# DLRM tower: two more tables looked up by one-hot matmul for the later row tiles, a shared schedule of passes over the row banks, and the first constants loaded from the scalar queue

A Trainium2 kernel in raw Bass, reviewed for correctness before it was run.

## The reference

~~~python
import numpy as np
import jax
import jax.numpy as jnp
def _softmax(x, axis=-1):
    return jax.nn.softmax(x, axis=axis)
def _gelu(x):
    return jax.nn.gelu(x, approximate=True)
def _silu(x):
    return jax.nn.silu(x)
def _sigmoid(x):
    return jax.nn.sigmoid(x)
def _layernorm(x, axis=-1, eps=1e-05):
    m = jnp.mean(x, axis=axis, keepdims=True)
    v = jnp.var(x, axis=axis, keepdims=True)
    return (x - m) / jnp.sqrt(v + eps)
def _scatter_add(tgt, idx, src, axis=0):
    return tgt.at[idx].add(src)
def _segment_sum(src, seg, n):
    return jax.ops.segment_sum(src, seg, n)
kernel_name = 'mk_dlrm_tower_d1_rec_r8_26dd7d'
def setup_inputs(seed: int=0):
    np.random.seed(seed)
    _w = jnp.asarray
    def _rec_inputs():
        import jax
        import jax.numpy as jnp
        _tk = jax.random.key(seed)
        ids = jnp.stack([jax.random.randint(jax.random.fold_in(_tk, 200 + f), (512,), 0, v, jnp.int32) for f, v in enumerate([1250, 1250, 12500, 1000, 1000, 1250, 125000, 1250, 1000, 1250, 1000, 1000, 1250, 12500, 1000, 1250, 12500, 1000, 12500, 1000, 1000, 12500, 12500, 12500, 1000, 1000])], axis=1)
        tbl_0 = 0.05 * jax.random.normal(jax.random.fold_in(_tk, 500 + 0), (1250, 128), jnp.float32)
        tbl_1 = 0.05 * jax.random.normal(jax.random.fold_in(_tk, 500 + 1), (1250, 128), jnp.float32)
        tbl_2 = 0.05 * jax.random.normal(jax.random.fold_in(_tk, 500 + 2), (12500, 128), jnp.float32)
        tbl_3 = 0.05 * jax.random.normal(jax.random.fold_in(_tk, 500 + 3), (1000, 128), jnp.float32)
        tbl_4 = 0.05 * jax.random.normal(jax.random.fold_in(_tk, 500 + 4), (1000, 128), jnp.float32)
        tbl_5 = 0.05 * jax.random.normal(jax.random.fold_in(_tk, 500 + 5), (1250, 128), jnp.float32)
        tbl_6 = 0.05 * jax.random.normal(jax.random.fold_in(_tk, 500 + 6), (125000, 128), jnp.float32)
        tbl_7 = 0.05 * jax.random.normal(jax.random.fold_in(_tk, 500 + 7), (1250, 128), jnp.float32)
        tbl_8 = 0.05 * jax.random.normal(jax.random.fold_in(_tk, 500 + 8), (1000, 128), jnp.float32)
        tbl_9 = 0.05 * jax.random.normal(jax.random.fold_in(_tk, 500 + 9), (1250, 128), jnp.float32)
        tbl_10 = 0.05 * jax.random.normal(jax.random.fold_in(_tk, 500 + 10), (1000, 128), jnp.float32)
        tbl_11 = 0.05 * jax.random.normal(jax.random.fold_in(_tk, 500 + 11), (1000, 128), jnp.float32)
        tbl_12 = 0.05 * jax.random.normal(jax.random.fold_in(_tk, 500 + 12), (1250, 128), jnp.float32)
        tbl_13 = 0.05 * jax.random.normal(jax.random.fold_in(_tk, 500 + 13), (12500, 128), jnp.float32)
        tbl_14 = 0.05 * jax.random.normal(jax.random.fold_in(_tk, 500 + 14), (1000, 128), jnp.float32)
        tbl_15 = 0.05 * jax.random.normal(jax.random.fold_in(_tk, 500 + 15), (1250, 128), jnp.float32)
        tbl_16 = 0.05 * jax.random.normal(jax.random.fold_in(_tk, 500 + 16), (12500, 128), jnp.float32)
        tbl_17 = 0.05 * jax.random.normal(jax.random.fold_in(_tk, 500 + 17), (1000, 128), jnp.float32)
        tbl_18 = 0.05 * jax.random.normal(jax.random.fold_in(_tk, 500 + 18), (12500, 128), jnp.float32)
        tbl_19 = 0.05 * jax.random.normal(jax.random.fold_in(_tk, 500 + 19), (1000, 128), jnp.float32)
        tbl_20 = 0.05 * jax.random.normal(jax.random.fold_in(_tk, 500 + 20), (1000, 128), jnp.float32)
        tbl_21 = 0.05 * jax.random.normal(jax.random.fold_in(_tk, 500 + 21), (12500, 128), jnp.float32)
        tbl_22 = 0.05 * jax.random.normal(jax.random.fold_in(_tk, 500 + 22), (12500, 128), jnp.float32)
        tbl_23 = 0.05 * jax.random.normal(jax.random.fold_in(_tk, 500 + 23), (12500, 128), jnp.float32)
        tbl_24 = 0.05 * jax.random.normal(jax.random.fold_in(_tk, 500 + 24), (1000, 128), jnp.float32)
        tbl_25 = 0.05 * jax.random.normal(jax.random.fold_in(_tk, 500 + 25), (1000, 128), jnp.float32)
        _rk = jax.random.fold_in(_tk, 7)
        r_dense_features = -0.000520686 + 1.00062 * jax.random.normal(jax.random.fold_in(_rk, 101), (512, 128), jnp.float32)
        W_top1 = 0.0405887 * jax.random.normal(jax.random.fold_in(_tk, 801), (607, 512), jnp.float32)
        W_top2 = 0.0441942 * jax.random.normal(jax.random.fold_in(_tk, 802), (512, 256), jnp.float32)
        W_top3 = 0.0625 * jax.random.normal(jax.random.fold_in(_tk, 803), (256, 1), jnp.float32)
        b_top1 = jnp.zeros((512,), jnp.float32)
        b_top2 = jnp.zeros((256,), jnp.float32)
        return (r_dense_features, ids, tbl_0, tbl_1, tbl_2, tbl_3, tbl_4, tbl_5, tbl_6, tbl_7, tbl_8, tbl_9, tbl_10, tbl_11, tbl_12, tbl_13, tbl_14, tbl_15, tbl_16, tbl_17, tbl_18, tbl_19, tbl_20, tbl_21, tbl_22, tbl_23, tbl_24, tbl_25, W_top1, b_top1, W_top2, b_top2, W_top3)
    r_dense_features, ids, tbl_0, tbl_1, tbl_2, tbl_3, tbl_4, tbl_5, tbl_6, tbl_7, tbl_8, tbl_9, tbl_10, tbl_11, tbl_12, tbl_13, tbl_14, tbl_15, tbl_16, tbl_17, tbl_18, tbl_19, tbl_20, tbl_21, tbl_22, tbl_23, tbl_24, tbl_25, W_top1, b_top1, W_top2, b_top2, W_top3 = _rec_inputs()
    def _L0_rec_setup():
        import jax, jax.numpy as jnp
        import numpy as np
        F = 26
        N = F + 1
        _TRIU_I, _TRIU_J = np.triu_indices(N, k=1)
        key = jax.random.key(seed)
        k1, k2 = jax.random.split(key)
        B, D = (2048, 128)
        dense_features = jax.random.normal(k1, (B, D), dtype=jnp.float32)
        sparse_features = jax.random.normal(k2, (B, F, D), dtype=jnp.float32)
        return {'dense_features': dense_features, 'sparse_features': sparse_features}
    _L0_rec_all = _L0_rec_setup()
    _L0_rec_in = {k: v for k, v in _L0_rec_all.items() if k in ()}
    del _L0_rec_all
    return {'r_dense_features': r_dense_features, 'ids': ids, 'tbl_0': tbl_0, 'tbl_1': tbl_1, 'tbl_2': tbl_2, 'tbl_3': tbl_3, 'tbl_4': tbl_4, 'tbl_5': tbl_5, 'tbl_6': tbl_6, 'tbl_7': tbl_7, 'tbl_8': tbl_8, 'tbl_9': tbl_9, 'tbl_10': tbl_10, 'tbl_11': tbl_11, 'tbl_12': tbl_12, 'tbl_13': tbl_13, 'tbl_14': tbl_14, 'tbl_15': tbl_15, 'tbl_16': tbl_16, 'tbl_17': tbl_17, 'tbl_18': tbl_18, 'tbl_19': tbl_19, 'tbl_20': tbl_20, 'tbl_21': tbl_21, 'tbl_22': tbl_22, 'tbl_23': tbl_23, 'tbl_24': tbl_24, 'tbl_25': tbl_25, 'W_top1': W_top1, 'b_top1': b_top1, 'W_top2': W_top2, 'b_top2': b_top2, 'W_top3': W_top3}
def reference(r_dense_features, ids, tbl_0, tbl_1, tbl_2, tbl_3, tbl_4, tbl_5, tbl_6, tbl_7, tbl_8, tbl_9, tbl_10, tbl_11, tbl_12, tbl_13, tbl_14, tbl_15, tbl_16, tbl_17, tbl_18, tbl_19, tbl_20, tbl_21, tbl_22, tbl_23, tbl_24, tbl_25, W_top1, b_top1, W_top2, b_top2, W_top3):
    import jax
    import jax.numpy as jnp
    def _L0_rec_ref(dense_features, sparse_features):
        import jax, jax.numpy as jnp
        import numpy as np
        F = 26
        N = F + 1
        _TRIU_I, _TRIU_J = np.triu_indices(N, k=1)
        combined = jnp.concatenate([dense_features[:, None, :], sparse_features], axis=1)
        interactions = jnp.einsum('bnd,bmd->bnm', combined, combined)
        interactions_flat = interactions[:, _TRIU_I, _TRIU_J]
        return jnp.concatenate([dense_features, interactions_flat], axis=1)
    e = jnp.stack([tbl_0[ids[:, 0]], tbl_1[ids[:, 1]], tbl_2[ids[:, 2]], tbl_3[ids[:, 3]], tbl_4[ids[:, 4]], tbl_5[ids[:, 5]], tbl_6[ids[:, 6]], tbl_7[ids[:, 7]], tbl_8[ids[:, 8]], tbl_9[ids[:, 9]], tbl_10[ids[:, 10]], tbl_11[ids[:, 11]], tbl_12[ids[:, 12]], tbl_13[ids[:, 13]], tbl_14[ids[:, 14]], tbl_15[ids[:, 15]], tbl_16[ids[:, 16]], tbl_17[ids[:, 17]], tbl_18[ids[:, 18]], tbl_19[ids[:, 19]], tbl_20[ids[:, 20]], tbl_21[ids[:, 21]], tbl_22[ids[:, 22]], tbl_23[ids[:, 23]], tbl_24[ids[:, 24]], tbl_25[ids[:, 25]]], axis=1)
    z = _L0_rec_ref(r_dense_features, e)
    z = z.reshape(z.shape[0], -1)
    h = jnp.concatenate([z, r_dense_features], axis=1)
    h = jnp.maximum(h @ W_top1 + b_top1, 0.0)
    h = jnp.maximum(h @ W_top2 + b_top2, 0.0)
    y = h @ W_top3
    return y
_drawn_inputs = setup_inputs
def setup_inputs(seed=0):
    import zlib
    import numpy as np
    out = dict(_drawn_inputs(seed))
    spreads = {'b_top1': (0.0, 0.1), 'b_top2': (0.0, 0.1)}
    factors = {}
    for name, (base, spread) in spreads.items():
        noise = np.random.default_rng([zlib.crc32(name.encode()), seed]).standard_normal(out[name].shape)
        drawn = base * np.exp(spread * noise) if base else spread * noise
        out[name] = jnp.asarray(drawn.astype(out[name].dtype))
    for name, factor in factors.items():
        out[name] = (out[name] * factor).astype(out[name].dtype)
    return out
~~~

## The kernel before

This version passed the check below.

~~~python
from contextlib import ExitStack
import numpy as np
import concourse.bass as bass
from concourse import mybir
ALU = mybir.AluOpType
ACT = mybir.ActivationFunctionType
F32 = mybir.dt.float32
F32R = mybir.dt.float32r
I32 = mybir.dt.int32
P = 128
B = 512
D = 128
F = 26
N = F + 1
NPAD = 32
TILES = B // P
BANK = 512
H1, H2 = 512, 256
M1, M2 = H1 // P, H2 // P
ONEHOT_TABLES = [4, 10, 11, 19, 20, 24, 25, 3, 8]
LOOKUP_FROM = [0] * 8 + [2 * P]
V = 1000
CH = 8
VP = V // CH
VP_A = VP // 16 * 16
NOH = len(ONEHOT_TABLES)
TABLE_RING = 4
WORK_RING = 2
ROWS_RING = 3
def is_gathered(f, t):
    return f not in ONEHOT_TABLES or t * P < LOOKUP_FROM[ONEHOT_TABLES.index(f)]
GATHERED = [f for f in range(F) if is_gathered(f, 0)]
SOURCES = [[0] + [f + 1 for f in GATHERED if is_gathered(f, t)] for t in range(TILES)]
GROUPS = [[s[i:i + 4] for i in range(0, len(s), 4)] for s in SOURCES]
GPT = len(GROUPS[0])
assert all(len(g) == GPT for g in GROUPS)
NG = GPT * TILES
HIGH, LOW = PARTS = range(2)
TRI = 3
TRIANGLE = []
_at = 0
for _i in range(0, N, TRI):
    TRIANGLE.append((_i, N - 1 - _i, _at))
    _at += TRI * (N - 1 - _i)
ZC = -(-_at // P)
ZUSED = _at
def runs(features):
    out = []
    for slot, n in enumerate(features):
        if out and out[-1][1] + out[-1][2] == n:
            out[-1][2] += 1
        else:
            out.append([slot, n, 1])
    return out
def weight_rows():
    first_row = [D + sum(N - 1 - a for a in range(i)) for i in range(N)]
    out = []
    for i, length, at in TRIANGLE:
        for u in range(TRI):
            row, z, left = first_row[i + u], at + u * length, N - 1 - (i + u)
            if out and out[-1][0] + out[-1][2] == row and out[-1][1] + out[-1][2] == z:
                out[-1][2] += left
            elif left > 0:
                out.append([row, z, left])
    cut = []
    for row, z, left in out:
        while left:
            k = min(left, P - z % P)
            cut.append((row, z, k))
            row, z, left = row + k, z + k, left - k
    return cut
def build(nc, dense, ids, ids_by_table, tables, w1, b1, w2, b2, w3, constants, out):
    with ExitStack() as ctx:
        def sb(name, shape, dt):
            return ctx.enter_context(nc.sbuf_tensor(name, shape, dt))
        def sem(name):
            return ctx.enter_context(nc.semaphore(name))
        consts = sb("consts", [P, P + CH], F32)
        ident, row_id = consts[:, 0:P], consts[:, P:P + CH]
        ids_sb = sb("ids_sb", [P, TILES, F], I32)
        dense_sb = sb("dense_sb", [P, TILES, D], F32)
        rows_sb = sb("rows_sb", [P, ROWS_RING, len(GATHERED), D], F32)
        xt = sb("xt", [P, B, NPAD], F32)
        table_sb = sb("table_sb", [VP, TABLE_RING, CH * D], F32)
        parts_sb = [sb(f"part{i}_sb", [VP, WORK_RING, CH * D], F32R) for i in PARTS]
        idrow = sb("idrow", [P, TABLE_RING, B], I32)
        onehot = sb("onehot", [VP, WORK_RING, CH, B], F32R)
        zz = sb("zz", [P, N + 1, NPAD], F32)
        z = sb("z", [P, ZC * P], F32)
        zt = sb("zt", [P, 2, ZC, P], F32)
        h1 = sb("h1", [P, 2, M1, P], F32)
        h2 = sb("h2", [P, 2, M2, P], F32)
        w1z = sb("w1z", [P, ZC, H1], F32)
        w1d = sb("w1d", [P, 3, H1], F32)
        w2_sb = sb("w2_sb", [P, M1, H2], F32)
        w3_sb = sb("w3_sb", [P, M2], F32)
        b1_sb = sb("b1_sb", [P, M1], F32)
        b2_sb = sb("b2_sb", [P, M2], F32)
        y_sb = sb("y_sb", [1, B], F32)
        def bank(name, banks=1):
            return ctx.enter_context(nc.psum_tensor(name, [P, banks, BANK], F32))
        ps_a = bank("ps_a", 2)
        ps_rows = bank("ps_rows", 2)
        ps_gram = bank("ps_gram", 2)
        ps_z = bank("ps_z")
        ps_h2 = bank("ps_h2")
        SPB = P // 4 // 2
        ids_landed = sem("ids_landed")
        consts_landed = sem("consts_landed")
        dense_landed = sem("dense_landed")
        w1d_landed = sem("w1d_landed")
        w1z_landed = sem("w1z_landed")
        layers_landed = sem("layers_landed")
        idrow_landed = [sem(f"idrow_landed{i}") for i in range(TABLE_RING)]
        table_landed = [sem(f"table_landed{i}") for i in range(TABLE_RING)]
        group_landed = [sem(f"group_landed{g}") for g in range(NG)]
        w1z_zeroed = sem("w1z_zeroed")
        pads_zeroed = sem("pads_zeroed")
        w1d_summed = sem("w1d_summed")
        onehot_ready = sem("onehot_ready")
        part_ready = [sem(f"part{i}_ready") for i in PARTS]
        lookup_done = sem("lookup_done")
        lookup_copied = sem("lookup_copied")
        group_turned = sem("group_turned")
        group_copied = sem("group_copied")
        gram_done = sem("gram_done")
        blocks_turned = sem("blocks_turned")
        triangle_packed = sem("triangle_packed")
        z_turned = sem("z_turned")
        z_copied = sem("z_copied")
        h1_done = sem("h1_done")
        h1_low_ready = sem("h1_low_ready")
        h1_high_ready = sem("h1_high_ready")
        h2_done = sem("h2_done")
        h2_ready = sem("h2_ready")
        y_done = sem("y_done")
        y_copied = sem("y_copied")
        stored = sem("stored")
        def diagonal(i, length):
            flat, step = zz[:, :, :].rearrange("p m n -> p (m n)"), NPAD + 1
            first = i * step + 1
            return flat[:, first:first + TRI * step].rearrange("p (r l) -> p r l", r=TRI)[:, :, 0:length]
        W1Z = weight_rows()
        TURNED = [[10, 11], [12, 13, 14, 15], [16, 17, 18], [19]]
        block = ctx.enter_context(nc.Block())
        @block.sync
        def _(sp):
            def load_table(h):
                s, f = h % TABLE_RING, ONEHOT_TABLES[h]
                if h >= TABLE_RING:
                    sp.wait_ge(lookup_done, h - TABLE_RING + 1)
                sp.dma_start(idrow[:, s, :], ids_by_table[f:f + 1, :].to_broadcast([P, B])).then_inc(idrow_landed[s], 16)
                rows = tables[f].rearrange("(p c) d -> p (c d)", c=CH)
                sp.dma_start(table_sb[0:VP_A, s, :], rows[0:VP_A, :]).then_inc(table_landed[s], 16)
                sp.dma_start(table_sb[VP_A:VP, s, :], rows[VP_A:VP, :]).then_inc(table_landed[s], 16)
            sp.dma_start(ids_sb[:, :, :], ids.rearrange("(t p) f -> p t f", p=P)).then_inc(ids_landed, 16)
            sp.dma_start(consts[:, :], constants).then_inc(consts_landed, 16)
            load_table(0)
            sp.dma_start(dense_sb[:, :, :], dense.rearrange("(t p) d -> p t d", p=P)).then_inc(dense_landed, 16)
            for h in range(1, TABLE_RING):
                load_table(h)
            sp.dma_start(w1d[:, 0, :], w1[0:D, :]).then_inc(w1d_landed, 16)
            sp.dma_start(w1d[:, 1, :], w1[w1.shape[0] - D:, :]).then_inc(w1d_landed, 16)
            sp.wait_ge(w1z_zeroed, 1)
            for row, at, count in W1Z:
                sp.dma_start(w1z[at % P:at % P + count, at // P, :], w1[row:row + count, :]).then_inc(w1z_landed, 16)
            for h in range(TABLE_RING, NOH):
                load_table(h)
            sp.dma_start(w2_sb[:, :, :], w2.rearrange("(m p) n -> p m n", p=P)).then_inc(layers_landed, 16)
            with nc.allow_non_contiguous_dma(reason="biases and the last layer's weights: a value per partition"):
                sp.dma_start(w3_sb[:, :], w3.rearrange("(m p) o -> p (m o)", p=P)).then_inc(layers_landed, 16)
                sp.dma_start(b1_sb[:, :], b1.rearrange("(m p) -> p m", p=P)).then_inc(layers_landed, 16)
                sp.dma_start(b2_sb[:, :], b2.rearrange("(m p) -> p m", p=P)).then_inc(layers_landed, 16)
            sp.wait_ge(y_copied, TILES)
            sp.dma_start(out.rearrange("b o -> o b"), y_sb[:, :]).then_inc(stored, 16)
            sp.wait_ge(stored, 16)
        @block.gpsimd
        def _(pool):
            pool.wait_ge(ids_landed, 16)
            for t in range(TILES):
                if t >= ROWS_RING:
                    pool.wait_ge(group_turned, GPT * (t - ROWS_RING + 1))
                for q, features in enumerate(GROUPS[t]):
                    for n in features:
                        if n > 0:
                            f = n - 1
                            pool.indirect_dma_start(
                                rows_sb[:, t % ROWS_RING, GATHERED.index(f), :], None, tables[f],
                                bass.IndirectOffsetOnAxis(ids_sb[:, t, f:f + 1], 0),
                            ).then_inc(group_landed[GPT * t + q], 16)
        @block.tensor
        def _(pe):
            def lookup(h, parts=PARTS):
                w, lo = h % WORK_RING, LOOKUP_FROM[h]
                if HIGH in parts and h >= 2:
                    pe.wait_ge(lookup_copied, h - 1)
                for part in parts:
                    pe.wait_ge(part_ready[part], h + 1)
                    for c in range(CH):
                        if part == HIGH:
                            pe.wait_ge(onehot_ready, CH * h + c + 1)
                        last = pe.matmul(ps_a[:, h % 2, lo:], parts_sb[part][:, w, c * D:(c + 1) * D],
                                         onehot[:, w, c, lo:], start=(part == HIGH and c == 0),
                                         stop=(part == LOW and c == CH - 1))
                if LOW in parts:
                    last.then_inc(lookup_done, 1)
            def turn_group(g):
                t, features = g // GPT, GROUPS[g // GPT][g % GPT]
                if g >= 2:
                    pe.wait_ge(group_copied, g - 1)
                if g == 0:
                    pe.wait_ge(consts_landed, 16)
                if 0 in features:
                    pe.wait_ge(dense_landed, 16)
                pe.wait_ge(group_landed[g], 16 * sum(n > 0 for n in features))
                for slot, n in enumerate(features):
                    src = rows_sb[:, t % ROWS_RING, GATHERED.index(n - 1), :] if n else dense_sb[:, t, :]
                    last = pe.transpose(ps_rows[:, g % 2, slot * P:(slot + 1) * P], src, ident)
                last.then_inc(group_turned, 1)
            def gram(t, quarter):
                if quarter == 0:
                    pe.wait_ge(group_copied, GPT * (t + 1))
                    pe.wait_ge(lookup_copied, sum(lo < (t + 1) * P for lo in LOOKUP_FROM))
                    pe.wait_ge(pads_zeroed, t + 1)
                    if t:
                        pe.wait_ge(blocks_turned, t)
                for b in range(quarter * 8, quarter * 8 + 8):
                    k, s = b // SPB, b % SPB
                    for j in range(4):
                        x = xt[:, t * P + 32 * j + b, :]
                        last = pe.matmul(ps_gram[32 * j:32 * j + 32, k, s * N:(s + 1) * N], x, x[:, 0:N],
                                         start=True, stop=True)
                if quarter == 3:
                    last.then_inc(gram_done, 1)
            def turn_z(t):
                pe.wait_ge(triangle_packed, t + 1 if t < TILES - 1 else t + 2)
                if t:
                    pe.wait_ge(z_copied, t)
                for c in range(ZC):
                    last = pe.transpose(ps_z[:, 0, c * P:(c + 1) * P], z[:, c * P:(c + 1) * P], ident)
                last.then_inc(z_turned, 1)
            def layer1_dense(t):
                if t == 0:
                    pe.wait_ge(w1d_summed, 1)
                    pe.wait_ge(lookup_copied, NOH)
                else:
                    pe.wait_ge(h1_low_ready, t)
                    pe.wait_ge(h1_high_ready, t)
                for m in range(M1):
                    pe.matmul(ps_a[:, m // 2, (m % 2) * P:(m % 2 + 1) * P], w1d[:, 2, m * P:(m + 1) * P],
                              xt[:, t * P:(t + 1) * P, 0], start=(m % 2 == 0), stop=False, skip_group_check=True)
            def layer1_pairs(t, k):
                if k == 0:
                    if t == 0:
                        pe.wait_ge(w1z_landed, 16 * len(W1Z))
                    pe.wait_ge(z_copied, t + 1)
                for m in range(2 * k, 2 * k + 2):
                    for c in range(ZC):
                        last = pe.matmul(ps_a[:, k, (m % 2) * P:(m % 2 + 1) * P], w1z[:, c, m * P:(m + 1) * P],
                                         zt[:, t % 2, c, :], start=False, stop=(c == ZC - 1), skip_group_check=True)
                last.then_inc(h1_done, 1)
            def layer2(t, half):
                if half == 0:
                    pe.wait_ge(layers_landed, 64)
                    if t:
                        pe.wait_ge(y_copied, t)
                pe.wait_ge(h1_high_ready if half else h1_low_ready, t + 1)
                for k in range(half * M1 // 2, (half + 1) * M1 // 2):
                    for m in range(M2):
                        last = pe.matmul(ps_h2[:, 0, m * P:(m + 1) * P], w2_sb[:, k, m * P:(m + 1) * P], h1[:, t % 2, k, :],
                                         start=(k == 0 and m == 0), stop=(k == M1 - 1), skip_group_check=True)
                if half:
                    last.then_inc(h2_done, 1)
            def layer3(t):
                pe.wait_ge(h2_ready, t + 1)
                for k in range(M2):
                    last = pe.matmul(ps_h2[0:1, 0, H2:H2 + P], w3_sb[:, k:k + 1], h2[:, t % 2, k, :],
                                     start=(k == 0), stop=(k == M2 - 1))
                last.then_inc(y_done, 1)
            for h in range(NOH - 1):
                lookup(h)
                turn_group(h)
            for g in range(NOH - 1, 2 * GPT):
                turn_group(g)
            gram(0, 0)
            for q, part in enumerate(PARTS):
                lookup(NOH - 1, [part])
                gram(0, q + 1)
            for g in TURNED[0]:
                turn_group(g)
            gram(0, 3)
            layer1_dense(0)
            for t in range(TILES):
                turn_z(t)
                if t + 1 < TILES:
                    turned = list(TURNED[t + 1])
                    if t + 2 == TILES:
                        turn_group(turned.pop(0))
                    gram(t + 1, 0)
                    layer1_pairs(t, 0)
                    gram(t + 1, 1)
                    if turned:
                        turn_group(turned.pop(0))
                    layer1_pairs(t, 1)
                    gram(t + 1, 2)
                    if turned:
                        turn_group(turned.pop(0))
                    layer2(t, 0)
                    if t + 2 < TILES:
                        layer2(t, 1)
                        gram(t + 1, 3)
                    else:
                        gram(t + 1, 3)
                        layer2(t, 1)
                    layer3(t)
                    for g in turned:
                        turn_group(g)
                    layer1_dense(t + 1)
                else:
                    layer1_pairs(t, 0)
                    layer1_pairs(t, 1)
                    layer2(t, 0)
                    layer2(t, 1)
                    layer3(t)
        BY_VECTOR = [len(TRIANGLE)] * (TILES - 1) + [len(TRIANGLE) - 4]
        @block.vector
        def _(dve):
            def zero_pads(t):
                dve.memset(xt[:, t * P:(t + 1) * P, N:NPAD], 0.0).then_inc(pads_zeroed, 1)
            dve.memset(w1z[:, :, :], 0.0).then_inc(w1z_zeroed, 1)
            zero_pads(0)
            dve.wait_ge(consts_landed, 16)
            for h in range(NOH):
                s, w = h % TABLE_RING, h % WORK_RING
                dve.wait_ge(idrow_landed[s], 16 * (h // TABLE_RING + 1))
                if h >= WORK_RING:
                    dve.wait_ge(lookup_done, h - WORK_RING + 1)
                for c in range(CH):
                    dve.tensor_scalar(onehot[:, w, c, LOOKUP_FROM[h]:], idrow[0:VP, s, LOOKUP_FROM[h]:],
                                      row_id[0:VP, c:c + 1], None, ALU.is_equal).then_inc(onehot_ready, 1)
                dve.wait_ge(part_ready[HIGH], h + 1)
                dve.tensor_tensor(parts_sb[LOW][:, w, :], table_sb[:, s, :], parts_sb[HIGH][:, w, :].bitcast(F32),
                                  ALU.subtract).then_inc(part_ready[LOW], 1)
            dve.memset(z[:, ZUSED:], 0.0)
            dve.wait_ge(w1d_landed, 32)
            dve.tensor_tensor(w1d[:, 2, :], w1d[:, 0, :], w1d[:, 1, :], ALU.add).then_inc(w1d_summed, 1)
            for t in range(1, TILES):
                zero_pads(t)
            for t in range(TILES):
                dve.wait_ge(gram_done, t + 1)
                if t:
                    dve.wait_ge(triangle_packed, t)
                dve.transpose(zz[:, 0:N, :], ps_gram[:, :, 0:SPB * N].rearrange("p k (s m) -> p m k s", m=N)) \
                   .then_inc(blocks_turned, 1)
                dve.wait_ge(blocks_turned, t + 1)
                if t:
                    dve.wait_ge(z_turned, t)
                for i, length, at in TRIANGLE[:BY_VECTOR[t]]:
                    last = dve.tensor_copy(
                        z[:, at:at + TRI * length].rearrange("p (r l) -> p r l", r=TRI),
                        diagonal(i, length))
                last.then_inc(triangle_packed, 1)
                dve.wait_ge(h1_done, 2 * (t + 1))
                if t == 0:
                    dve.wait_ge(layers_landed, 64)
                if t >= 2:
                    dve.wait_ge(h2_done, t - 1)
                for m in range(M1 // 2, M1):
                    last = dve.tensor_scalar(h1[:, t % 2, m, :], ps_a[:, 1, (m % 2) * P:(m % 2 + 1) * P],
                                             b1_sb[:, m:m + 1], 0.0, ALU.add, ALU.max)
                last.then_inc(h1_high_ready, 1)
        @block.scalar
        def _(act):
            def round_table(h):
                s, w = h % TABLE_RING, h % WORK_RING
                act.wait_ge(table_landed[s], 32 * (h // TABLE_RING + 1))
                if h >= WORK_RING:
                    act.wait_ge(lookup_done, h - WORK_RING + 1)
                act.copy(parts_sb[HIGH][:, w, :], table_sb[:, s, :]).then_inc(part_ready[HIGH], 1)
            def copy_lookup(h):
                act.wait_ge(lookup_done, h + 1)
                lo = LOOKUP_FROM[h]
                act.copy(xt[:, lo:, ONEHOT_TABLES[h] + 1], ps_a[:, h % 2, lo:]).then_inc(lookup_copied, 1)
            def copy_group(g):
                t = g // GPT
                act.wait_ge(group_turned, g + 1)
                for slot, n, count in runs(GROUPS[t][g % GPT]):
                    last = act.copy(
                        xt[:, t * P:(t + 1) * P, n:n + count],
                        ps_rows[:, g % 2, slot * P:(slot + count) * P].rearrange("p (n b) -> p b n", n=count))
                last.then_inc(group_copied, 1)
            def pack_triangle(t):
                act.wait_ge(blocks_turned, t + 1)
                if t:
                    act.wait_ge(z_turned, t)
                for i, length, at in TRIANGLE[BY_VECTOR[t]:]:
                    last = act.copy(z[:, at:at + TRI * length].rearrange("p (r l) -> p r l", r=TRI),
                                    diagonal(i, length))
                last.then_inc(triangle_packed, 1)
            def copy_z(t):
                act.wait_ge(z_turned, t + 1)
                if t >= 2:
                    act.wait_ge(h1_done, 2 * (t - 1))
                act.copy(zt[:, t % 2, :, :], ps_z[:, 0, 0:ZC * P].rearrange("p (c b) -> p c b", c=ZC)).then_inc(z_copied, 1)
            def relu1_low(t):
                act.wait_ge(h1_done, 2 * t + 1)
                if t == 0:
                    act.wait_ge(layers_landed, 64)
                if t >= 2:
                    act.wait_ge(h2_done, t - 1)
                for m in range(M1 // 2):
                    last = act.activation(h1[:, t % 2, m, :], ps_a[:, 0, m * P:(m + 1) * P], ACT.Relu, bias=b1_sb[:, m:m + 1])
                last.then_inc(h1_low_ready, 1)
            def relu2(t):
                act.wait_ge(h2_done, t + 1)
                if t >= 2:
                    act.wait_ge(y_done, t - 1)
                for m in range(M2):
                    last = act.activation(h2[:, t % 2, m, :], ps_h2[:, 0, m * P:(m + 1) * P], ACT.Relu, bias=b2_sb[:, m:m + 1])
                last.then_inc(h2_ready, 1)
            def copy_y(t):
                act.wait_ge(y_done, t + 1)
                act.copy(y_sb[:, t * P:(t + 1) * P], ps_h2[0:1, 0, H2:H2 + P]).then_inc(y_copied, 1)
            for h in range(WORK_RING):
                round_table(h)
            for h in range(NOH - 1):
                copy_lookup(h)
                if h + WORK_RING < NOH:
                    round_table(h + WORK_RING)
                copy_group(h)
            for g in range(NOH - 1, 2 * GPT):
                copy_group(g)
            copy_lookup(NOH - 1)
            for g in TURNED[0]:
                copy_group(g)
            for t in range(TILES):
                if BY_VECTOR[t] < len(TRIANGLE):
                    pack_triangle(t)
                copy_z(t)
                turned = list(TURNED[t + 1]) if t + 1 < TILES else []
                if t + 2 == TILES:
                    copy_group(turned.pop(0))
                relu1_low(t)
                if turned:
                    copy_group(turned.pop(0))
                if turned:
                    copy_group(turned.pop(0))
                relu2(t)
                copy_y(t)
                for g in turned:
                    copy_group(g)
_INPUTS = ["r_dense_features", "ids"] + [f"tbl_{f}" for f in range(F)] + ["W_top1", "b_top1", "W_top2", "b_top2", "W_top3"]
def kernel(**inputs):
    import concourse.bacc as bacc
    from concourse.bass_utils import run_bass_kernel_spmd
    nc = bacc.Bacc("TRN2", target_bir_lowering=False, num_devices=1)
    arrays = {name: np.ascontiguousarray(inputs[name]) for name in _INPUTS}
    arrays["ids_by_table"] = np.ascontiguousarray(np.asarray(inputs["ids"]).T)
    constants = np.zeros((P, P + CH), np.float32)
    constants[:, 0:P] = np.eye(P, dtype=np.float32)
    constants[:, P:] = np.arange(P * CH, dtype=np.float32).reshape(P, CH)
    arrays["constants"] = constants
    a = {name: nc.dram_tensor(name, x.shape, mybir.dt.from_np(x.dtype), kind="ExternalInput").ap()
         for name, x in arrays.items()}
    out = nc.dram_tensor("y", (B, 1), F32, kind="ExternalOutput").ap()
    build(nc, a["r_dense_features"], a["ids"], a["ids_by_table"], [a[f"tbl_{f}"] for f in range(F)],
          a["W_top1"], a["b_top1"], a["W_top2"], a["b_top2"], a["W_top3"], a["constants"], out)
    result = run_bass_kernel_spmd(nc, [arrays], core_ids=[0])
    return result.results[0]["y"]
~~~

## The change

The change moves tables 14 and 17 from row gathers to one-hot matmul lookups for the tiles that come late enough, and lets table 8's lookup start at tile 1. This shortens the gathers to 19 groups. The two new lookups run inside the main loop and share `ps_rows` with the transposed groups, with one list, `PASSES`, fixing the order, the bank parity and the `pass_copied` counts. The identity and the row numbers become separate tensors. The scalar queue loads the row numbers and the first table's ids, so that the first one-hot can begin sooner.

~~~diff
--- before.py
+++ after.py
@@ -16,10 +16,11 @@
 TILES = B // P
 BANK = 512
 H1, H2 = 512, 256
 M1, M2 = H1 // P, H2 // P
-ONEHOT_TABLES = [4, 10, 11, 19, 20, 24, 25, 3, 8]
-LOOKUP_FROM = [0] * 8 + [2 * P]
+ONEHOT_TABLES = [4, 10, 11, 19, 20, 24, 25, 3, 8, 14, 17]
+LOOKUP_FROM = [0] * 8 + [P, 2 * P, 3 * P]
+EARLY = 9
 V = 1000
 CH = 8
 VP = V // CH
 VP_A = VP // 16 * 16
@@ -30,12 +31,22 @@
 def is_gathered(f, t):
     return f not in ONEHOT_TABLES or t * P < LOOKUP_FROM[ONEHOT_TABLES.index(f)]
 GATHERED = [f for f in range(F) if is_gathered(f, 0)]
 SOURCES = [[0] + [f + 1 for f in GATHERED if is_gathered(f, t)] for t in range(TILES)]
-GROUPS = [[s[i:i + 4] for i in range(0, len(s), 4)] for s in SOURCES]
-GPT = len(GROUPS[0])
-assert all(len(g) == GPT for g in GROUPS)
-NG = GPT * TILES
+GROUPS = [(t, s[i:i + 4]) for t, s in enumerate(SOURCES) for i in range(0, len(s), 4)]
+BEFORE_LOOP = [10]
+AT_START = [[11], [15], [18], []]
+LATE = [9, 10, None, None]
+AT_END = [[12, 13, 14], [16, 17], [], []]
+FIRST_GROUPS = sum(t < 2 for t, _ in GROUPS)
+PASSES = [("rows", g) for g in list(range(FIRST_GROUPS)) + BEFORE_LOOP]
+for _t in range(TILES):
+    PASSES += [("rows", g) for g in AT_START[_t]]
+    PASSES += [("lookup", LATE[_t])] if LATE[_t] is not None else []
+    PASSES += [("rows", g) for g in AT_END[_t]]
+assert [g for kind, g in PASSES if kind == "rows"] == list(range(len(GROUPS)))
+PASS_OF_GROUP = [PASSES.index(("rows", g)) for g in range(len(GROUPS))]
+LAST_PASS = [max(PASS_OF_GROUP[g] for g, (t, _) in enumerate(GROUPS) if t == tile) for tile in range(TILES)]
 HIGH, LOW = PARTS = range(2)
 TRI = 3
 TRIANGLE = []
 _at = 0
@@ -68,16 +79,17 @@
             k = min(left, P - z % P)
             cut.append((row, z, k))
             row, z, left = row + k, z + k, left - k
     return cut
-def build(nc, dense, ids, ids_by_table, tables, w1, b1, w2, b2, w3, constants, out):
+def build(nc, dense, ids, ids_by_table, tables, w1, b1, w2, b2, w3, identity, table_rows, out):
     with ExitStack() as ctx:
         def sb(name, shape, dt):
             return ctx.enter_context(nc.sbuf_tensor(name, shape, dt))
         def sem(name):
             return ctx.enter_context(nc.semaphore(name))
-        consts = sb("consts", [P, P + CH], F32)
-        ident, row_id = consts[:, 0:P], consts[:, P:P + CH]
+        ident_sb = sb("ident_sb", [P, P], F32)
+        row_id = sb("row_id", [P, CH], F32)
+        ident = ident_sb[:, :]
         ids_sb = sb("ids_sb", [P, TILES, F], I32)
         dense_sb = sb("dense_sb", [P, TILES, D], F32)
         rows_sb = sb("rows_sb", [P, ROWS_RING, len(GATHERED), D], F32)
         xt = sb("xt", [P, B, NPAD], F32)
@@ -105,25 +117,26 @@
         ps_z = bank("ps_z")
         ps_h2 = bank("ps_h2")
         SPB = P // 4 // 2
         ids_landed = sem("ids_landed")
-        consts_landed = sem("consts_landed")
+        ident_landed = sem("ident_landed")
+        row_id_landed = sem("row_id_landed")
         dense_landed = sem("dense_landed")
         w1d_landed = sem("w1d_landed")
         w1z_landed = sem("w1z_landed")
         layers_landed = sem("layers_landed")
         idrow_landed = [sem(f"idrow_landed{i}") for i in range(TABLE_RING)]
         table_landed = [sem(f"table_landed{i}") for i in range(TABLE_RING)]
-        group_landed = [sem(f"group_landed{g}") for g in range(NG)]
+        group_landed = [sem(f"group_landed{g}") for g in range(len(GROUPS))]
         w1z_zeroed = sem("w1z_zeroed")
         pads_zeroed = sem("pads_zeroed")
         w1d_summed = sem("w1d_summed")
         onehot_ready = sem("onehot_ready")
         part_ready = [sem(f"part{i}_ready") for i in PARTS]
         lookup_done = sem("lookup_done")
         lookup_copied = sem("lookup_copied")
         group_turned = sem("group_turned")
-        group_copied = sem("group_copied")
+        pass_copied = sem("pass_copied")
         gram_done = sem("gram_done")
         blocks_turned = sem("blocks_turned")
         triangle_packed = sem("triangle_packed")
         z_turned = sem("z_turned")
@@ -140,23 +153,23 @@
             flat, step = zz[:, :, :].rearrange("p m n -> p (m n)"), NPAD + 1
             first = i * step + 1
             return flat[:, first:first + TRI * step].rearrange("p (r l) -> p r l", r=TRI)[:, :, 0:length]
         W1Z = weight_rows()
-        TURNED = [[10, 11], [12, 13, 14, 15], [16, 17, 18], [19]]
         block = ctx.enter_context(nc.Block())
         @block.sync
         def _(sp):
             def load_table(h):
                 s, f = h % TABLE_RING, ONEHOT_TABLES[h]
                 if h >= TABLE_RING:
                     sp.wait_ge(lookup_done, h - TABLE_RING + 1)
-                sp.dma_start(idrow[:, s, :], ids_by_table[f:f + 1, :].to_broadcast([P, B])).then_inc(idrow_landed[s], 16)
+                if h > 0:
+                    sp.dma_start(idrow[:, s, :], ids_by_table[f:f + 1, :].to_broadcast([P, B])).then_inc(idrow_landed[s], 16)
                 rows = tables[f].rearrange("(p c) d -> p (c d)", c=CH)
                 sp.dma_start(table_sb[0:VP_A, s, :], rows[0:VP_A, :]).then_inc(table_landed[s], 16)
                 sp.dma_start(table_sb[VP_A:VP, s, :], rows[VP_A:VP, :]).then_inc(table_landed[s], 16)
             sp.dma_start(ids_sb[:, :, :], ids.rearrange("(t p) f -> p t f", p=P)).then_inc(ids_landed, 16)
-            sp.dma_start(consts[:, :], constants).then_inc(consts_landed, 16)
             load_table(0)
+            sp.dma_start(ident_sb[:, :], identity).then_inc(ident_landed, 16)
             sp.dma_start(dense_sb[:, :, :], dense.rearrange("(t p) d -> p t d", p=P)).then_inc(dense_landed, 16)
             for h in range(1, TABLE_RING):
                 load_table(h)
             sp.dma_start(w1d[:, 0, :], w1[0:D, :]).then_inc(w1d_landed, 16)
@@ -176,52 +189,60 @@
             sp.wait_ge(stored, 16)
         @block.gpsimd
         def _(pool):
             pool.wait_ge(ids_landed, 16)
-            for t in range(TILES):
-                if t >= ROWS_RING:
-                    pool.wait_ge(group_turned, GPT * (t - ROWS_RING + 1))
-                for q, features in enumerate(GROUPS[t]):
-                    for n in features:
-                        if n > 0:
-                            f = n - 1
-                            pool.indirect_dma_start(
-                                rows_sb[:, t % ROWS_RING, GATHERED.index(f), :], None, tables[f],
-                                bass.IndirectOffsetOnAxis(ids_sb[:, t, f:f + 1], 0),
-                            ).then_inc(group_landed[GPT * t + q], 16)
+            for g, (t, features) in enumerate(GROUPS):
+                if t >= ROWS_RING and t != GROUPS[g - 1][0]:
+                    pool.wait_ge(group_turned, sum(u <= t - ROWS_RING for u, _ in GROUPS))
+                for n in features:
+                    if n > 0:
+                        f = n - 1
+                        pool.indirect_dma_start(
+                            rows_sb[:, t % ROWS_RING, GATHERED.index(f), :], None, tables[f],
+                            bass.IndirectOffsetOnAxis(ids_sb[:, t, f:f + 1], 0),
+                        ).then_inc(group_landed[g], 16)
         @block.tensor
         def _(pe):
             def lookup(h, parts=PARTS):
                 w, lo = h % WORK_RING, LOOKUP_FROM[h]
-                if HIGH in parts and h >= 2:
-                    pe.wait_ge(lookup_copied, h - 1)
+                if h < EARLY:
+                    o = ps_a[:, h % 2, lo:]
+                    if HIGH in parts and h >= 2:
+                        pe.wait_ge(lookup_copied, h - 1)
+                else:
+                    i = PASSES.index(("lookup", h))
+                    o = ps_rows[:, i % 2, lo:]
+                    if HIGH in parts:
+                        pe.wait_ge(pass_copied, i - 1)
                 for part in parts:
                     pe.wait_ge(part_ready[part], h + 1)
                     for c in range(CH):
                         if part == HIGH:
                             pe.wait_ge(onehot_ready, CH * h + c + 1)
-                        last = pe.matmul(ps_a[:, h % 2, lo:], parts_sb[part][:, w, c * D:(c + 1) * D],
+                        last = pe.matmul(o, parts_sb[part][:, w, c * D:(c + 1) * D],
                                          onehot[:, w, c, lo:], start=(part == HIGH and c == 0),
                                          stop=(part == LOW and c == CH - 1))
                 if LOW in parts:
                     last.then_inc(lookup_done, 1)
             def turn_group(g):
-                t, features = g // GPT, GROUPS[g // GPT][g % GPT]
-                if g >= 2:
-                    pe.wait_ge(group_copied, g - 1)
+                i, (t, features) = PASS_OF_GROUP[g], GROUPS[g]
+                if i >= 2:
+                    pe.wait_ge(pass_copied, i - 1)
                 if g == 0:
-                    pe.wait_ge(consts_landed, 16)
+                    pe.wait_ge(ident_landed, 16)
                 if 0 in features:
                     pe.wait_ge(dense_landed, 16)
-                pe.wait_ge(group_landed[g], 16 * sum(n > 0 for n in features))
+                if features != [0]:
+                    pe.wait_ge(group_landed[g], 16 * sum(n > 0 for n in features))
                 for slot, n in enumerate(features):
                     src = rows_sb[:, t % ROWS_RING, GATHERED.index(n - 1), :] if n else dense_sb[:, t, :]
-                    last = pe.transpose(ps_rows[:, g % 2, slot * P:(slot + 1) * P], src, ident)
+                    last = pe.transpose(ps_rows[:, i % 2, slot * P:(slot + 1) * P], src, ident)
                 last.then_inc(group_turned, 1)
             def gram(t, quarter):
                 if quarter == 0:
-                    pe.wait_ge(group_copied, GPT * (t + 1))
-                    pe.wait_ge(lookup_copied, sum(lo < (t + 1) * P for lo in LOOKUP_FROM))
+                    pe.wait_ge(pass_copied, 1 + max([LAST_PASS[t]] + [PASSES.index(("lookup", h)) for h in range(EARLY, NOH)
+                                                                     if LOOKUP_FROM[h] < (t + 1) * P]))
+                    pe.wait_ge(lookup_copied, sum(lo < (t + 1) * P for lo in LOOKUP_FROM[:EARLY]))
                     pe.wait_ge(pads_zeroed, t + 1)
                     if t:
                         pe.wait_ge(blocks_turned, t)
                 for b in range(quarter * 8, quarter * 8 + 8):
@@ -241,9 +262,9 @@
                 last.then_inc(z_turned, 1)
             def layer1_dense(t):
                 if t == 0:
                     pe.wait_ge(w1d_summed, 1)
-                    pe.wait_ge(lookup_copied, NOH)
+                    pe.wait_ge(lookup_copied, EARLY)
                 else:
                     pe.wait_ge(h1_low_ready, t)
                     pe.wait_ge(h1_high_ready, t)
                 for m in range(M1):
@@ -276,62 +297,62 @@
                 for k in range(M2):
                     last = pe.matmul(ps_h2[0:1, 0, H2:H2 + P], w3_sb[:, k:k + 1], h2[:, t % 2, k, :],
                                      start=(k == 0), stop=(k == M2 - 1))
                 last.then_inc(y_done, 1)
-            for h in range(NOH - 1):
+            for h in range(EARLY - 1):
                 lookup(h)
                 turn_group(h)
-            for g in range(NOH - 1, 2 * GPT):
+            for g in range(EARLY - 1, FIRST_GROUPS):
                 turn_group(g)
             gram(0, 0)
-            for q, part in enumerate(PARTS):
-                lookup(NOH - 1, [part])
-                gram(0, q + 1)
-            for g in TURNED[0]:
+            lookup(EARLY - 1, [HIGH])
+            gram(0, 1)
+            lookup(EARLY - 1, [LOW])
+            gram(0, 2)
+            for g in BEFORE_LOOP:
                 turn_group(g)
             gram(0, 3)
             layer1_dense(0)
-            for t in range(TILES):
+            for t in range(TILES - 1):
                 turn_z(t)
-                if t + 1 < TILES:
-                    turned = list(TURNED[t + 1])
-                    if t + 2 == TILES:
-                        turn_group(turned.pop(0))
-                    gram(t + 1, 0)
-                    layer1_pairs(t, 0)
-                    gram(t + 1, 1)
-                    if turned:
-                        turn_group(turned.pop(0))
-                    layer1_pairs(t, 1)
-                    gram(t + 1, 2)
-                    if turned:
-                        turn_group(turned.pop(0))
-                    layer2(t, 0)
-                    if t + 2 < TILES:
-                        layer2(t, 1)
-                        gram(t + 1, 3)
-                    else:
-                        gram(t + 1, 3)
-                        layer2(t, 1)
-                    layer3(t)
-                    for g in turned:
-                        turn_group(g)
-                    layer1_dense(t + 1)
+                for g in AT_START[t]:
+                    turn_group(g)
+                gram(t + 1, 0)
+                layer1_pairs(t, 0)
+                gram(t + 1, 1)
+                if LATE[t] is not None:
+                    lookup(LATE[t], [HIGH])
+                layer1_pairs(t, 1)
+                gram(t + 1, 2)
+                if LATE[t] is not None:
+                    lookup(LATE[t], [LOW])
+                layer2(t, 0)
+                if t < TILES - 2:
+                    layer2(t, 1)
+                    gram(t + 1, 3)
                 else:
-                    layer1_pairs(t, 0)
-                    layer1_pairs(t, 1)
-                    layer2(t, 0)
+                    gram(t + 1, 3)
                     layer2(t, 1)
-                    layer3(t)
+                layer3(t)
+                for g in AT_END[t]:
+                    turn_group(g)
+                layer1_dense(t + 1)
+            t = TILES - 1
+            turn_z(t)
+            layer1_pairs(t, 0)
+            layer1_pairs(t, 1)
+            layer2(t, 0)
+            layer2(t, 1)
+            layer3(t)
         BY_VECTOR = [len(TRIANGLE)] * (TILES - 1) + [len(TRIANGLE) - 4]
         @block.vector
         def _(dve):
             def zero_pads(t):
                 dve.memset(xt[:, t * P:(t + 1) * P, N:NPAD], 0.0).then_inc(pads_zeroed, 1)
             dve.memset(w1z[:, :, :], 0.0).then_inc(w1z_zeroed, 1)
             zero_pads(0)
-            dve.wait_ge(consts_landed, 16)
-            for h in range(NOH):
+            dve.wait_ge(row_id_landed, 16)
+            def prepare_lookup(h):
                 s, w = h % TABLE_RING, h % WORK_RING
                 dve.wait_ge(idrow_landed[s], 16 * (h // TABLE_RING + 1))
                 if h >= WORK_RING:
                     dve.wait_ge(lookup_done, h - WORK_RING + 1)
@@ -340,8 +361,10 @@
                                       row_id[0:VP, c:c + 1], None, ALU.is_equal).then_inc(onehot_ready, 1)
                 dve.wait_ge(part_ready[HIGH], h + 1)
                 dve.tensor_tensor(parts_sb[LOW][:, w, :], table_sb[:, s, :], parts_sb[HIGH][:, w, :].bitcast(F32),
                                   ALU.subtract).then_inc(part_ready[LOW], 1)
+            for h in range(EARLY + 1):
+                prepare_lookup(h)
             dve.memset(z[:, ZUSED:], 0.0)
             dve.wait_ge(w1d_landed, 32)
             dve.tensor_tensor(w1d[:, 2, :], w1d[:, 0, :], w1d[:, 1, :], ALU.add).then_inc(w1d_summed, 1)
             for t in range(1, TILES):
@@ -359,8 +382,11 @@
                     last = dve.tensor_copy(
                         z[:, at:at + TRI * length].rearrange("p (r l) -> p r l", r=TRI),
                         diagonal(i, length))
                 last.then_inc(triangle_packed, 1)
+                if t == 0:
+                    for h in range(EARLY + 1, NOH):
+                        prepare_lookup(h)
                 dve.wait_ge(h1_done, 2 * (t + 1))
                 if t == 0:
                     dve.wait_ge(layers_landed, 64)
                 if t >= 2:
@@ -379,17 +405,18 @@
                 act.copy(parts_sb[HIGH][:, w, :], table_sb[:, s, :]).then_inc(part_ready[HIGH], 1)
             def copy_lookup(h):
                 act.wait_ge(lookup_done, h + 1)
                 lo = LOOKUP_FROM[h]
-                act.copy(xt[:, lo:, ONEHOT_TABLES[h] + 1], ps_a[:, h % 2, lo:]).then_inc(lookup_copied, 1)
+                bank = ps_a[:, h % 2, lo:] if h < EARLY else ps_rows[:, PASSES.index(("lookup", h)) % 2, lo:]
+                act.copy(xt[:, lo:, ONEHOT_TABLES[h] + 1], bank).then_inc(lookup_copied if h < EARLY else pass_copied, 1)
             def copy_group(g):
-                t = g // GPT
+                i, (t, features) = PASS_OF_GROUP[g], GROUPS[g]
                 act.wait_ge(group_turned, g + 1)
-                for slot, n, count in runs(GROUPS[t][g % GPT]):
+                for slot, n, count in runs(features):
                     last = act.copy(
                         xt[:, t * P:(t + 1) * P, n:n + count],
-                        ps_rows[:, g % 2, slot * P:(slot + count) * P].rearrange("p (n b) -> p b n", n=count))
-                last.then_inc(group_copied, 1)
+                        ps_rows[:, i % 2, slot * P:(slot + count) * P].rearrange("p (n b) -> p b n", n=count))
+                last.then_inc(pass_copied, 1)
             def pack_triangle(t):
                 act.wait_ge(blocks_turned, t + 1)
                 if t:
                     act.wait_ge(z_turned, t)
@@ -420,50 +447,49 @@
                 last.then_inc(h2_ready, 1)
             def copy_y(t):
                 act.wait_ge(y_done, t + 1)
                 act.copy(y_sb[:, t * P:(t + 1) * P], ps_h2[0:1, 0, H2:H2 + P]).then_inc(y_copied, 1)
+            f = ONEHOT_TABLES[0]
+            act.dma_start(row_id[:, :], table_rows).then_inc(row_id_landed, 16)
+            act.dma_start(idrow[:, 0, :], ids_by_table[f:f + 1, :].to_broadcast([P, B])).then_inc(idrow_landed[0], 16)
             for h in range(WORK_RING):
                 round_table(h)
-            for h in range(NOH - 1):
+            for h in range(EARLY - 1):
                 copy_lookup(h)
-                if h + WORK_RING < NOH:
-                    round_table(h + WORK_RING)
+                round_table(h + WORK_RING)
                 copy_group(h)
-            for g in range(NOH - 1, 2 * GPT):
+            for g in range(EARLY - 1, FIRST_GROUPS):
                 copy_group(g)
-            copy_lookup(NOH - 1)
-            for g in TURNED[0]:
+            copy_lookup(EARLY - 1)
+            for h in range(EARLY - 1 + WORK_RING, NOH):
+                round_table(h)
+            for g in BEFORE_LOOP:
                 copy_group(g)
             for t in range(TILES):
                 if BY_VECTOR[t] < len(TRIANGLE):
                     pack_triangle(t)
                 copy_z(t)
-                turned = list(TURNED[t + 1]) if t + 1 < TILES else []
-                if t + 2 == TILES:
-                    copy_group(turned.pop(0))
+                for g in AT_START[t]:
+                    copy_group(g)
                 relu1_low(t)
-                if turned:
-                    copy_group(turned.pop(0))
-                if turned:
-                    copy_group(turned.pop(0))
+                if LATE[t] is not None:
+                    copy_lookup(LATE[t])
                 relu2(t)
                 copy_y(t)
-                for g in turned:
+                for g in AT_END[t]:
                     copy_group(g)
 _INPUTS = ["r_dense_features", "ids"] + [f"tbl_{f}" for f in range(F)] + ["W_top1", "b_top1", "W_top2", "b_top2", "W_top3"]
 def kernel(**inputs):
     import concourse.bacc as bacc
     from concourse.bass_utils import run_bass_kernel_spmd
     nc = bacc.Bacc("TRN2", target_bir_lowering=False, num_devices=1)
     arrays = {name: np.ascontiguousarray(inputs[name]) for name in _INPUTS}
     arrays["ids_by_table"] = np.ascontiguousarray(np.asarray(inputs["ids"]).T)
-    constants = np.zeros((P, P + CH), np.float32)
-    constants[:, 0:P] = np.eye(P, dtype=np.float32)
-    constants[:, P:] = np.arange(P * CH, dtype=np.float32).reshape(P, CH)
-    arrays["constants"] = constants
+    arrays["identity"] = np.eye(P, dtype=np.float32)
+    arrays["table_rows"] = np.arange(P * CH, dtype=np.float32).reshape(P, CH)
     a = {name: nc.dram_tensor(name, x.shape, mybir.dt.from_np(x.dtype), kind="ExternalInput").ap()
          for name, x in arrays.items()}
     out = nc.dram_tensor("y", (B, 1), F32, kind="ExternalOutput").ap()
     build(nc, a["r_dense_features"], a["ids"], a["ids_by_table"], [a[f"tbl_{f}"] for f in range(F)],
-          a["W_top1"], a["b_top1"], a["W_top2"], a["b_top2"], a["W_top3"], a["constants"], out)
+          a["W_top1"], a["b_top1"], a["W_top2"], a["b_top2"], a["W_top3"], a["identity"], a["table_rows"], out)
     result = run_bass_kernel_spmd(nc, [arrays], core_ids=[0])
     return result.results[0]["y"]
~~~

## The check

The check is the build for the chip, then a run in the instruction-level simulator with its race detector on. The run must end, and the outputs must be finite and agree with the reference within bounds. The ways it can end:

A. it passes
B. a data race: two accesses to the same memory (SBUF, PSUM or DRAM) that nothing orders, a PSUM bank conflict among them
C. a semaphore race: a wait that different increments can meet, or an increment or clear that is not ordered with a wait and can change what the wait sees
D. deadlock or hang: instructions wait on each other for ever, whether the build finds the cycle, the simulator stops, or the run times out
E. NaN or inf turns up in an output or on the way
F. wrong values: finite, but they differ from the reference by more than the check allows
G. a read of memory that was never written or still holds another tile's data, or an access out of bounds
H. the build refuses the kernel: no space, an operand or instruction that the hardware rules do not allow, or a check of the builder such as low-precision accumulation
I. the chip stops the program with an error

## The review, before the run

**Schedule tables.** `GATHERED` still has 18 entries: 15 tables never looked up, plus 8, 14 and 17. The tiles have 19, 18, 17 and 16 sources, so 5+5+5+4 = 19 groups and `FIRST_GROUPS` is 10. `PASSES` is groups 0–11 at 0–11, lookup 9 at 12, groups 12–15 at 13–16, lookup 10 at 17, groups 16–18 at 18–20. The order assert holds. `LAST_PASS` is [4, 9, 15, 20].

**Order of `pass_copied`.** Only ACT increments it. ACT copies groups 0–7, 8–9, 10, 11, lookup 9, groups 12–15, lookup 10, groups 16–18. That is exactly `PASSES`, so a count of k means that passes 0 to k−1 are copied.

**`ps_rows` (the riskiest sharing).**
- Lookup 9 takes bank 0 and waits for 11, which covers pass 10, the bank's last user. Group 13 (pass 14) reuses bank 0 after 13, which includes lookup 9's copy.
- Lookup 10 takes bank 1 and waits for 16, which covers pass 15. Group 17 (pass 19) waits for 18.
- Between the HIGH and LOW halves PE runs `layer1_pairs(t, 1)` and `gram(t + 1, 2)`. These write `ps_a` and `ps_gram`, so no `start` clears the open sum.
- ACT reads only after `lookup_done` reaches h+1, which is incremented after LOW.

**`xt` before each gram.**
- gram(0) waits for 5 passes and 8 early copies; gram(1) for 10 and 9.
- gram(2) waits for 16, which covers pass 12, the writer of column 15. gram(3) waits for 21, which covers pass 17, the writer of column 18.
- Column 9 is gathered in tile 0 and looked up from 128; column 15 is gathered in tiles 0–1; column 18 in tiles 0–2. All 27 columns are covered.
- Late copies write `xt` from 256 or 384 while PE reads tile 1 or tile 2, so the bytes are disjoint.

**`ps_a`.** `layer1_dense(0)` waits `lookup_copied` ≥ `EARLY` (9). The late lookups do not use `ps_a`.

**Rings.**
- `prepare_lookup(10)` and `round_table(10)` reuse slot 0 of `onehot` and the parts after `lookup_done` ≥ 9, so lookup 8 has finished. Table slot 2 is reloaded after `lookup_done` ≥ 7. Waits of 48 and 96 match three loads.
- Tile 3's gathers reuse row slot 0 after `group_turned` ≥ 5, which is all of tile 0.

**Moved loads.** ACT loads `row_id` and `idrow[:, 0, :]`; SP skips the latter through `if h > 0`. `idrow_landed[0]` now receives increments from two queues. SP's h=4 load follows `lookup_done` ≥ 1, which follows the one-hot of lookup 0, which follows DVE's wait for 16. Both the slot and the semaphore are therefore ordered. Counts remain 16, 32, 48.

**Deadlock.**
- DVE prepares 0–9 up front. Number 9 needs `lookup_done` ≥ 8 and `round_table(9)`, which ACT runs right after `copy_lookup(7)`.
- `round_table(10)` needs lookup 8, which PE finishes before `gram(0, 2)`. DVE prepares 10 after packing tile 0, and PE needs it only in trip 1.
- In each loop trip, `copy_lookup(LATE[t])` precedes `relu2`, and PE finishes the LOW half before `layer2(t, 0)`. No cycle appears.
- `gram(2, 0)` needs `copy_group(14)`, queued on ACT ahead of `copy_z(1)`, and PE has already turned that group.

**Space, shapes, numerics.** SBUF is about 198 KiB per partition, unchanged, because 512 + 32 bytes replace the 544 of `consts`. PSUM is still 8 banks. Tables 14 and 17 have 1000 rows, as `V` requires. The one-hot is written and read over the same `lo:` range, so nothing unwritten is read. The HIGH plus LOW split is unchanged. Lookup 10 uses a 128-column float32r matmul, a narrower width than before but nothing on the page forbids it.

**Least trusted place:** lookups and groups sharing `ps_rows` under one count, then the two-queue `idrow_landed[0]`. Both close with the numbers above.

Chances: A 88%, B 3%, C 3%, D 2%, E 0.5%, F 1%, G 1%, H 1%, I 0.5%.

Forecast: A.

## The result

The version passed the check.

## Why

The pass agrees with the review's arithmetic. No earlier try and no run with a part left out is shown, so what follows about slips is read from the code and marked not run.

**`ps_rows` shared by groups and late lookups.** `PASSES` puts groups 0–11 at 0–11, lookup 9 at 12, groups 12–15 at 13–16, lookup 10 at 17 and groups 16–18 at 18–20. ACT copies in that same order, so `pass_copied` at k means that passes 0 to k−1 have left their banks. PE waits in the same numbering, with `pe.wait_ge(pass_copied, i - 1)`. Lookup 9 writes bank 0 after a count of 11, which includes pass 10. Lookup 10 writes bank 1 after 16, which includes pass 15. A looser wait, say `i - 2`, would not by itself have ordered PE's write behind ACT's read of the same bank (not run). For these two lookups, earlier waits on PE cover the same reads: `gram(2, 0)` already waits for 16 ahead of lookup 10, and `layer1_pairs(0, 0)` waits `z_copied` ≥ 1 ahead of lookup 9, where ACT has `copy_group(10)` before `copy_z(0)`.

**The open sum.** Each late lookup runs HIGH, then `layer1_pairs(t, 1)` and `gram(t + 1, 2)`, then LOW. Those two write `ps_a` and `ps_gram`, never the lookup's bank. The skill page "PSUM — Partial Sum Buffer" says that a first matmul's start clears the accumulate bits of its whole bank in the quadrants it writes. A start in the lookup's own bank at that point could therefore have made LOW overwrite HIGH (not run).

**Two counters for lookups.** Early copies raise `lookup_copied`, late ones `pass_copied`. The waits were split to match: `pe.wait_ge(lookup_copied, EARLY)` in `layer1_dense`, and `LOOKUP_FROM[:EARLY]` in `gram`. `lookup_copied` ends at 9. `layer1_dense(0)` comes before the loop on PE, and the late lookups come inside it. Left at `NOH`, which is now 11, the wait could never have been met (not run).

**Columns of `xt`.** Table 8 is gathered for tile 0, table 14 for tiles 0–1, table 17 for tiles 0–2, and lookups fill the rest. `gram(2, 0)` waits for 16 passes and `gram(3, 0)` for 21. `LAST_PASS` alone gives these numbers, since 15 and 20 exceed the lookup positions 12 and 17. The late copies write from row 256 or 384, while `gram(1)` or `gram(2)` reads only lower rows.

**`idrow_landed[0]` fed by two queues.** ACT starts the load for lookup 0 and SP those for 4 and 8. SP's load 4 waits `lookup_done` ≥ 1. That needs lookup 0's one-hots, which DVE builds only after its own wait for 16. Without `if h > 0`, two loads would have written the slot and either could have met that wait (not run).

**Preparing lookup 10.** DVE does it in trip 0, after packing the triangle. It needs `lookup_done` ≥ 9 and ACT's `round_table(10)`. PE finishes lookup 8 before `gram(0, 2)`, and ACT's call stands before its loop. Neither needs anything that DVE does later.

**What the pass does not settle.** It does not single out which wait was necessary, gives no margin to the value bounds, and says nothing of time gained.

## On a chip

The pass leaves open the speed, and whether the chip's float32r products round as the simulator's do; nothing shown bears on the latter. Bank collisions, which the skill page "PSUM — Partial Sum Buffer" says raise an error on silicon, are kept off `ps_rows` by the parity, PE's `pass_copied` waits and ACT's `group_turned` and `lookup_done` waits in the code.

## The review in hindsight

The forecast of A was right. The step that decided it was writing `PASSES` out with numbers and setting ACT's copy order beside it: "That is exactly `PASSES`, so a count of k means that passes 0 to k−1 are copied." With that fixed, each bank reuse became a comparison of two integers. The `idrow_landed[0]` step was just as sound: it followed the chain from SP's `lookup_done` wait back to DVE's wait for 16 instead of stopping at the fact that two queues share a semaphore.

One line is thinner than the rest. On `ps_a` the review says that `layer1_dense(0)` waits for `EARLY`, but not that 9 is also the most `lookup_copied` can ever reach. A wait above that ceiling would hang, there or in `gram`, whose slice `LOOKUP_FROM[:EARLY]` keeps its count within it. The conclusion is unaffected.

## What to carry to other kernels

When two kinds of work come to share a ring of PSUM banks under one counter, write the whole sequence out with positions, and check that the consumer's program order and the producer's waits use the same numbering. When some increments move to another semaphore, recompute the final value of the old one and compare every wait on it with that total. When a matmul group is left open across other work, list the banks that the work in between writes.
